# A change to a kernel

A Trainium2 kernel in raw Bass. Each change is traced through the code before it is run; then its result is given, and at the end why.

## The kernel

This version passes the check below. Parts that the changes do not touch are left out, as marked.

~~~python
from contextlib import ExitStack
from itertools import islice, zip_longest
import concourse.bass as bass
from concourse import mybir
F32 = mybir.dt.float32
F32R = mybir.dt.float32r
ALU = mybir.AluOpType
ACT = mybir.ActivationFunctionType
AX_X = mybir.AxisListType.X
P = 128
PAIR = 2
RING = 3
RB = 64
# ... lines 14 to 19 left out
def seq(per, pair, k):
    return pair * per + k
def f32(ap):
    return ap.bitcast(F32)
def build(nc, T, out):
    x_d, cond_d = T["x"], T["cond_2048"]
    B, S, D = x_d.shape
    TE = cond_d.shape[1]
    NP = B // PAIR
    C = D // P
    H0, H1 = 8, 16
    HC = H1 // C
    D0, D1 = D // H0, D // H1
# ... lines 33 to 39 stand in the diff
            return root.enter_context(nc.semaphore(name))
        def sb(ctx, name, shape, dt=F32):
            return ctx.enter_context(nc.sbuf_tensor(name, shape, dt))
        ps = [root.enter_context(nc.psum_tensor(f"bank{i}", [P, 512], F32)) for i in range(8)]
        w_hi = sb(root, "w_hi", [P, 4, C, D], F32R)
        w_lo = sb(root, "w_lo", [P, 4, C, D], F32R)
        ident = sb(root, "ident", [P, P])
        ones = sb(root, "ones", [RB, P], F32R)
        bias_rows = sb(root, "bias_rows", [RB, 3, D], F32R)
        half_gain = sb(root, "half_gain", [P, 2, C, B])
# ... lines 50 to 57 stand in the diff
        at = 0
        for name in ("L0_cond_ln_w", "L0_cond_ln_b", "L0_cond_ln2_w", "L0_cond_ln2_b", "L0_cond_b_emb",
                     "L1_cond_norm_w", "L1_cond_norm_b", "L1_cond_sb_norm_w", "L1_cond_sb_norm_b",
                     "L1_cond_emb_b", "L1_cond_q_b", "L1_cond_k_b"):
            n = T[name].shape[0] // P
            vec_rows[name] = (at, n)
            at += n
        n_vec = at
# ... lines 66 to 115 stand in the diff
        for name, (r, n) in vec_rows.items():
            loads.append((vec_in[r:r + n, :], T[name].rearrange("(c p) -> c p", p=P)))
        block = ctx.enter_context(nc.Block())
        @block.sync
# ... lines 120 to 130 stand in the diff
            nc.gpsimd.memset(ident[:], 0.0).then_inc(zeroed, 1)
            pool.wait_ge(zeroed, 1)
            nc.gpsimd.affine_select(out=ident[:], in_=ident[:], compare_op=ALU.not_equal, fill=1.0, base=0,
                                    pattern=[[-1, P]], channel_multiplier=1).then_inc(ident_ready, 1)
# ... lines 135 to 140 stand in the diff
            nc.scalar.activation(cond_tanh[:], cond[:], ACT.Tanh, scale=0.5).then_inc(tanh_ready, 1)
            act.wait_ge(vec_ps, 1)
            nc.scalar.activation(vec[:, 0:n_vec], ps[0][:, 0:n_vec], ACT.Copy).then_inc(vec_ready, 1)
            act.wait_ge(mask_ps, 1)
# ... lines 145 to 155 stand in the diff
            dve.wait_ge(mask_step, 2)
            nc.vector.reduce_max(mask_top[:], mask_term[:], AX_X).then_inc(mask_step, 1)
            dve.wait_ge(mask_step, 3)
            for n in range(2):
                last = nc.vector.tensor_scalar(mask_term[:, n, :], mask_term[:, n, :], mask_top[:, n:n + 1], None,
                                               ALU.subtract)
            last.then_inc(mask_step, 1)
            dve.wait_ge(mask_step, 4)
# ... lines 164 to 178 stand in the diff
                    last = nc.vector.tensor_scalar(shift[:, n, c, :], ps[4 + n][:, (C + c) * B:(C + c + 1) * B],
                                                   vcol(be, C + c), None, ALU.add)
                last.then_inc(emb_step, 1)
# ... lines 182 to 189 left out
                nc.vector.tensor_scalar(half_shift[:, n], shift[:, n], 0.5, None, ALU.mult).then_inc(emb_step, 1)
        @block.tensor
        def _(pe):
            pe.wait_ge(ident_ready, 1)
            pe.wait_ge(small_in, 16 * len(loads))
            nc.tensor.transpose(ps[0][:, 0:n_vec], vec_in[:], ident[0:n_vec, 0:n_vec]).then_inc(vec_ps, 1)
# ... lines 196 to 248 stand in the diff
                                                    vec[:, off + c:off + c + 1], start=(c == 0), stop=(c == C - 1))
                else:
                    for c in range(C):
                        last = nc.tensor.matmul(ps[n][0:1, :], vec[:, off + c:off + c + 1], raw[n][:, c, :],
                                                start=(c == 0), stop=(c == C - 1))
# ... lines 254 to 297 stand in the diff
        yield nc.tensor.matmul(bank[:, :], a_hi[:, c, b, :], w_hi[:, m, c, :], start=False, stop=False)
        yield nc.tensor.matmul(bank[:, :], a_lo[:, c, b, :], w_hi[:, m, c, :], start=False, stop=False)
        yield nc.tensor.matmul(bank[:, :], a_hi[:, c, b, :], w_lo[:, m, c, :], start=False, stop=(c == C - 1))
# ... lines 301 to 305 left out
        last = nc.tensor.matmul(dst, w_lo[:, m, c, fs], a_hi[:, c], start=False, stop=(c == C - 1))
    return last
def run(steps):
    last = None
    for last in steps:
# ... lines 311 to 313 left out
    for _ in islice(zip_longest(one, other), n):
        pass
def bodies(eng, NP, body):
    body(0, True, True, False)
    with eng.Fori(1, NP - 2) as i:
# ... lines 319 to 326 stand in the diff
    DV = P + 1
    DY = P + HB
    xr = sb(ctx, "xr", [P, RING, PAIR, D])
    xn = sb(ctx, "xn", [P, PAIR, D])
    xT_hi = sb(ctx, "xT_hi", [P, C, PAIR, P], F32R)
    xT_lo = sb(ctx, "xT_lo", [P, C, PAIR, P], F32R)
# ... lines 333 to 349 left out
    stats = sb(ctx, "stats", [P, PAIR, 6])
# ... lines 351 to 353 left out
    ve = sb(ctx, "ve", [P, PAIR])
    ve_y = sb(ctx, "ve_y", [P, PAIR])
    rstd = sb(ctx, "rstd", [P, PAIR])
# ... lines 357 to 365 stand in the diff
    block = ctx.enter_context(nc.Block())
# ... lines 367 to 379 stand in the diff
                sp.dma_start(x1_d[prev * PAIR + b], x1[:, b]).then_inc(s["stored"], 16)
            sp.wait_ge(s["stored"], seq(16 * PAIR, prev, 16 * PAIR))
        def body(i, first, more, last):
# ... lines 383 to 389 stand in the diff
    @block.gpsimd
    def _(pool):
        nc.gpsimd.memset(f32(mask_rows[:]), 1.0).then_inc(s["rows_preset"], 1)
        def inverse_root(n, var, e, to, var_eps_sem, rstd_sem, pair):
            nc.gpsimd.tensor_tensor(e[:], var[:, :, 1], eps[:], ALU.add).then_inc(var_eps_sem, 1)
            pool.wait_ge(var_eps_sem, seq(1, pair, 1))
            nc.gpsimd.tensor_tensor(to[:], e[:], neg_half[:], ALU.pow).then_inc(rstd_sem, 1)
        def end(prev):
            pool.wait_ge(s["y_var"], seq(1, prev, 1))
            inverse_root(0, mv_y, ve_y, rstd_y, s["y_var_eps"], s["y_rstd"], prev)
            nc.gpsimd.tensor_copy(gains[:, 0], half_gain[:, 0, :, bass.ds(prev * PAIR, PAIR)])
            nc.gpsimd.tensor_copy(gains[:, 1], half_shift[:, 0, :, bass.ds(prev * PAIR, PAIR)]).then_inc(s["gains"], 1)
        def norm(pair):
            pool.wait_ge(s["var"], seq(1, pair, 1))
            inverse_root(1, mv, ve, rstd, s["var_eps"], s["rstd"], pair)
        def low_parts(prev):
            for b in range(PAIR):
                pool.wait_ge(s["h_hi"], seq(PAIR, prev, b + 1))
                nc.gpsimd.tensor_tensor(h_lo[:, :, b, :], hs[:, b], f32(h_hi[:, :, b, :]),
                                        ALU.subtract).then_inc(s["h_lo"], 1)
        norm(0)
        def body(i, first, more, last):
            if not first:
                end(i - 1)
            if not last:
                norm(i + 1)
            if not first:
                low_parts(i - 1)
        bodies(pool, NP, body)
        end(NP - 1)
        low_parts(NP - 1)
    @block.vector
    def _(dve):
        nc.vector.memset(v[:], 1.0)
        nc.vector.memset(att[:], 0.0).then_inc(s["preset"], 1)
        dve.wait_ge(s["preset"], 1)
# ... lines 426 to 432 stand in the diff
            nc.vector.tensor_copy(seen[:], eps[:, 0:1])
            for b in range(PAIR):
                last = nc.vector.bn_aggr(mv[:, b], stats[:, b])
            last.then_inc(s["var"], 1)
        def norm(pair, slot):
            dve.wait_ge(s["rstd"], seq(1, pair, 1))
            for b in range(PAIR):
                nc.vector.tensor_scalar(xn[:, b], xr[:, slot, b], mv[:, b, 0:1], rstd[:, b:b + 1], ALU.subtract,
                                        ALU.mult).then_inc(s["xn"], 1)
        def x_low(pair, banks):
            for b in range(PAIR):
                dve.wait_ge(s["xT_hi"], seq(PAIR, pair, b + 1))
                nc.vector.tensor_tensor(xT_lo[:, :, b, :], banks[b][:, :].rearrange("p (c t) -> p c t", c=C),
                                        f32(xT_hi[:, :, b, :]), ALU.subtract).then_inc(s["xT_lo"], 1)
        def end_norm(prev):
            dve.wait_ge(s["y_rstd"], seq(1, prev, 1))
            for b in range(PAIR):
                nc.vector.tensor_scalar(z[:, b], z[:, b], mv_y[:, b, 0:1], rstd_y[:, b:b + 1], ALU.subtract,
                                        ALU.mult).then_inc(s["z"], 1)
# ... lines 452 to 558 left out
    def _(act):
        def x_high(pair, banks):
            for b in range(PAIR):
                act.wait_ge(s["xT_ps"], seq(PAIR, pair, b + 1))
                nc.scalar.activation(xT_hi[:, :, b, :], banks[b][:, :].rearrange("p (c t) -> p c t", c=C),
                                     ACT.Copy).then_inc(s["xT_hi"], 1)
        def key_exps(i):
            for j in range(2):
                act.wait_ge(s["k_neg"], seq(2, i, j + 1))
                for c in (2 * j, 2 * j + 1):
                    for b in range(PAIR):
                        at = (c - 2 * j) * PAIR * P + b * P
# ... lines 571 to 581 left out
        def h_high(prev):
            for b in range(PAIR):
                act.wait_ge(s["silu"], seq(PAIR, prev, b + 1))
                nc.scalar.activation(h_hi[:, :, b, :], hs[:, b], ACT.Copy).then_inc(s["h_hi"], 1)
        def values(i, b):
            act.wait_ge(s["v_ps"], seq(PAIR, i, b + 1))
            nc.scalar.activation(v[:, b, :, 0:P], ps[4 + b][:, :].rearrange("p (c d) -> p c d", c=C), ACT.Copy,
                                 scale=mask_now[:, b:b + 1]).then_inc(s["v"], 1)
        def query_T(i):
            for b in range(PAIR):
                act.wait_ge(s["q_tr"], seq(PAIR, i, b + 1))
                nc.scalar.activation(qT[:, b], ps[(6, 4)[b]][:, :].rearrange("p (c t) -> p c t", c=C),
                                     ACT.Copy).then_inc(s["qT"], 1)
        act.wait_ge(s["preset"], 2)
        x_high(0, (ps[2], ps[3]))
        def body(i, first, more, last):
            nc.scalar.activation(mask_now[:], mask_col[:, 0, bass.ds(i * PAIR, PAIR)], ACT.Copy)\
                .then_inc(s["masks"], 1)
# ... lines 600 to 603 left out
            act.wait_ge(s["masks"], seq(1, i, 1))
# ... lines 605 to 611 left out
        bodies(act, NP, body)
        tanhs(NP - 1)
        h_high(NP - 1)
# ... lines 615 to 621 stand in the diff
                for c in range(C):
                    last = nc.tensor.transpose(ps[2 + b][:, c * P:(c + 1) * P], xn[:, b, c * P:(c + 1) * P], ident[:])
                last.then_inc(s["xT_ps"], 1)
# ... lines 625 to 630 left out
        def out_rows(prev):
            for b in range(PAIR):
                pe.wait_ge(s["h_lo"], seq(PAIR, prev, b + 1))
                run(project_rows(nc, w_hi, w_lo, O, h_hi, h_lo, b, ps[b], C, ones,
                                 bias_rows[:, BO, :])).then_inc(s["o_ps"], 1)
        x_transposed(0)
        def body(i, first, more, last):
# ... lines 638 to 644 stand in the diff
                    done.then_inc(s["kT_ps"], 1)
            if not first:
                pe.wait_ge(s["y"], seq(PAIR, i - 1, PAIR))
            for b in range(PAIR):
                run(project_rows(nc, w_hi, w_lo, Q, xT_hi, xT_lo, b, ps[2 + b], C, ones,
                                 bias_rows[:, BQ, :])).then_inc(s["q_ps"], 1)
            if not first:
                z_transposed(i - 1)
            for b in range(PAIR):
                run(project_rows(nc, w_hi, w_lo, V, xT_hi, xT_lo, b, ps[4 + b], C, ones,
                                 bias_rows[:, BV, :])).then_inc(s["v_ps"], 1)
# ... lines 656 to 658 left out
            for b in range(PAIR):
                pe.wait_ge(s["q_exp"], seq(PAIR, i, b + 1))
                pe.wait_ge(s["v"], seq(PAIR, i, b + 1 if b == 0 else PAIR))
                for c in range(C):
                    done = nc.tensor.transpose(ps[(6, 4)[b]][:, c * P:(c + 1) * P], q_exp[:, b, c * P:(c + 1) * P],
                                               ident[:])
                done.then_inc(s["q_tr"], 1)
                for c in range(C):
                    done = nc.tensor.transpose(ps[(7, 5)[b]][:, c * P:(c + 1) * P], k_exp[:, c, b, :], ident[:])
# ... lines 668 to 670 left out
            for b in range(PAIR):
# ... lines 672 to 676 left out
                for c in range(C):
                    done = nc.tensor.matmul(ps[banks[c // 2]][:, (c % 2) * DV:(c % 2 + 1) * DV], k_rows[:, b, c, :],
# ... lines 679 to 682 left out
            for b in range(PAIR):
                banks = ((4, 5), (2, 3))[b]
                pe.wait_ge(s["att"], seq(PAIR, i, b + 1))
                for c in range(C):
                    done = nc.tensor.matmul(ps[banks[c // 2]][:, (c % 2) * DY:(c % 2 + 1) * DY], qT[:, b, c, :],
# ... lines 688 to 692 left out
def layer1(nc, ctx, sem, sb, ps, x1_d, out, w_hi, w_lo, ident, ones, bias_rows, qk_bias,
# ... lines 694 to 696 left out
    DV = DH + 1
# ... lines 698 to 700 left out
    xn = sb(ctx, "xn1", [P, PAIR, D])
    xT_hi = sb(ctx, "xT_hi1", [P, C, PAIR, P], F32R)
    xT_lo = sb(ctx, "xT_lo1", [P, C, PAIR, P], F32R)
# ... lines 704 to 719 left out
    stats = sb(ctx, "stats1", [P, PAIR, 6])
# ... lines 721 to 725 left out
    rstd = sb(ctx, "rstd1", [P, PAIR])
# ... lines 727 to 736 left out
    QK_BANKS = ((2, 3), (0, 1))
# ... lines 738 to 745 left out
    block = ctx.enter_context(nc.Block())
    @block.sync
    def _(sp):
        sp.wait_ge(s["preset"], 2)
        def load(pair, slot):
            sp.dma_start(xr[:, slot], x1_d[bass.ds(pair * PAIR, PAIR)].rearrange("b t d -> t b d")).then_inc(s["x_in"], 16)
        load(0, 0)
        load(1, 1)
        def restack(i, first):
# ... lines 755 to 761 stand in the diff
                rows = slice(DH * a, DH * a + DH)
                for r, (q, k) in enumerate(((Q_HI, K_HI), (Q_LO, K_HI), (Q_HI, K_LO))):
                    sp.dma_start(f32(stack[DH * r:DH * r + DH, :, a]),
                                 f32(parts[rows, q:k + 1:k - q])).then_inc(s["stack"], 16)
        def shift(i, b):
            sp.wait_ge(s["top_T"], seq(PAIR, i, b + 1))
            sp.dma_start(f32(stack[ROW_SHIFT:ROW_SHIFT + 1, 0, :, :, b, :]).rearrange("o a c t -> o (a c) t"),
                         f32(top_T[:, b, :])).then_inc(s[f"shift{b}"], 16)
        def store(prev, b):
            sp.wait_ge(s["out"], seq(PAIR, prev + 1, b + 1))
            sp.dma_start(out[prev * PAIR + b], y_out[:, b]).then_inc(s["stored"], 16)
        def body(i, first, more, last):
# ... lines 774 to 778 left out
            if not first:
                store(i - 1, 1)
                sp.wait_ge(s["stored"], seq(16 * PAIR, i - 1, 16 * PAIR))
# ... lines 782 to 789 left out
    def _(pool):
        nc.gpsimd.memset(f32(stack[ROW_MASK:ROW_MASK + 3]), 1.0).then_inc(s["preset"], 1)
        def end_rstd(prev, b):
            pool.wait_ge(s["y_var"], seq(PAIR, prev, b + 1))
            nc.gpsimd.tensor_tensor(ve_y[:, b:b + 1], mv_y[:, b, 1:2], eps[:, 0:1], ALU.add).then_inc(s["y_var_eps"], 1)
            pool.wait_ge(s["y_var_eps"], seq(PAIR, prev, b + 1))
            nc.gpsimd.tensor_tensor(rstd_y[:, b:b + 1], ve_y[:, b:b + 1], neg_half[:, 0:1],
                                    ALU.pow).then_inc(s["y_rstd"], 1)
        def end_gains(prev):
            nc.gpsimd.tensor_copy(gains[:, 0], half_gain[:, 1, :, bass.ds(prev * PAIR, PAIR)])
            nc.gpsimd.tensor_copy(gains[:, 1], half_shift[:, 1, :, bass.ds(prev * PAIR, PAIR)]).then_inc(s["gains"], 1)
        def norm(pair):
            pool.wait_ge(s["var"], seq(1, pair, 1))
            nc.gpsimd.tensor_tensor(ve[:], mv[:, :, 1], eps[:], ALU.add).then_inc(s["var_eps"], 1)
            pool.wait_ge(s["var_eps"], seq(1, pair, 1))
            nc.gpsimd.tensor_tensor(rstd[:], ve[:], neg_half[:], ALU.pow).then_inc(s["rstd"], 1)
        def low_part(prev, b):
            pool.wait_ge(s["h_hi"], seq(PAIR, prev, b + 1))
            nc.gpsimd.tensor_tensor(h_lo[:, :, b, :], hs[:, b], f32(h_hi[:, :, b, :]), ALU.subtract).then_inc(s["h_lo"], 1)
        norm(0)
        def body(i, first, more, last):
            if not last:
                norm(i + 1)
            if not first:
                end_rstd(i - 1, 0)
                end_gains(i - 1)
                low_part(i - 1, 0)
                end_rstd(i - 1, 1)
                low_part(i - 1, 1)
        bodies(pool, NP, body)
        end_rstd(NP - 1, 0)
        end_gains(NP - 1)
        end_rstd(NP - 1, 1)
        low_part(NP - 1, 0)
        low_part(NP - 1, 1)
    @block.vector
    def _(dve):
# ... lines 827 to 846 left out
        def qk_low(i, n):
            for c in range(C):
                if c % 2 == 0:
                    dve.wait_ge(s["qk_hi"], seq(2 * C, i, (1 - n) * C + c + 2))
                at = (c % 2) * PAIR * P
# ... lines 852 to 855 left out
        def maxima(i, b, banks):
            for j in banks:
                dve.wait_ge(s["s_ps"], seq(PAIR * C, i, b * C + j + 1))
                nc.vector.tensor_reduce(top[:, b, :].rearrange("p (a c) -> p a c", c=C)[:, :, j],
                                        ps[S_BANKS[j]][:, :].rearrange("p (h t) -> p h t", h=HB), AX_X, ALU.max,
                                        negate=True).then_inc(s["top"], 1)
# ... lines 862 to 896 left out
        def body(i, first, more, last):
# ... lines 898 to 914 left out
            maxima(i, 0, (2,))
            if not first:
                end_silu(i - 1, 1)
# ... lines 918 to 927 stand in the diff
        for b in range(PAIR):
            end_outputs(NP - 1, b)
            end_norm(NP - 1, b)
# ... lines 931 to 935 left out
    def _(act):
        def x_high(pair, b):
            act.wait_ge(s["xT_ps"], seq(PAIR, pair, b + 1))
            nc.scalar.activation(xT_hi[:, :, b, :], ps[X_BANKS[b]][:, :].rearrange("p (c t) -> p c t", c=C),
                                 ACT.Copy).then_inc(s["xT_hi"], 1)
        def qk_high(i, n, chunks):
            for c in chunks:
                if c % 2 == 0:
                    act.wait_ge(s["qk_ps"], seq(C, i, (1 - n) * 2 + c // 2 + 1))
                at = (c % 2) * PAIR * P
# ... lines 946 to 954 left out
        def values(i, b, first):
# ... lines 956 to 958 left out
            nc.scalar.activation(v[:, b, :, 0:DH], ps[V_BANKS[b]][:, :].rearrange("p (h d) -> p h d", h=H), ACT.Copy,
                                 scale=mask_now[:, b:b + 1]).then_inc(s["v"], 1)
        def gate(prev, b):
# ... lines 962 to 964 left out
            for c in range(C):
                last = nc.scalar.activation(g[:, b, c, :], ps[Z_BANKS[b]][:, c * P:(c + 1) * P], ACT.Identity,
                                            scale=gains[:, 0, c, b:b + 1], bias=gains[:, 1, c, b:b + 1])
# ... lines 968 to 971 left out
        def h_high(prev, b):
            act.wait_ge(s["silu"], seq(PAIR, prev, b + 1))
            nc.scalar.activation(h_hi[:, :, b, :], hs[:, b], ACT.Copy).then_inc(s["h_hi"], 1)
        def shift_out(i, b):
            act.wait_ge(s["top_ps"], seq(PAIR, i, b + 1))
            nc.scalar.activation(top_T[:, b, :], ps[T_BANKS[b]][0:H, 0:P], ACT.Copy).then_inc(s["top_T"], 1)
        act.wait_ge(s["preset"], 2)
        x_high(0, 0)
        x_high(0, 1)
        def body(i, first, more, last):
            nc.scalar.activation(mask_now[:], mask_col[:, 1, bass.ds(i * PAIR, PAIR)], ACT.Copy).then_inc(s["masks"], 1)
# ... lines 983 to 988 left out
            qk_high(i, 0, range(C))
            act.wait_ge(s["masks"], seq(1, i, 1))
            values(i, 0, first)
# ... lines 992 to 1008 stand in the diff
        exps(NP - 1, 0)
        exps(NP - 1, 1)
        for b in range(PAIR):
# ... lines 1012 to 1016 left out
    def _(pe):
        pe.wait_ge(s["preset"], 2)
        def x_transposed(pair, b, first):
            pe.wait_ge(s["xn"], seq(PAIR, pair, b + 1))
            if not first:
                pe.wait_ge(s["y"], seq(PAIR, pair - 2, PAIR))
            for c in range(C):
                last = nc.tensor.transpose(ps[X_BANKS[b]][:, c * P:(c + 1) * P], xn[:, b, c * P:(c + 1) * P], ident[:])
            last.then_inc(s["xT_ps"], 1)
# ... lines 1026 to 1030 left out
        def out_rows(prev, b):
            pe.wait_ge(s["h_lo"], seq(PAIR, prev, b + 1))
            done = None
# ... lines 1034 to 1037 left out
        def projected(i, n, chunks):
            for f in chunks:
                dst = ps[QK_BANKS[n][f // 2]][:, (f % 2) * PAIR * P:(f % 2 + 1) * PAIR * P]
                done = project_features(nc, w_hi, w_lo, n, f, xT_hi, xT_lo, dst, C, True)
                if f % 2:
                    done.then_inc(s["qk_ps"], 1)
        def value_rows(i, b):
            pe.wait_ge(s["qk_lo"], seq(2 * C, i, 2 * (b + 1)))
            done = None
# ... lines 1047 to 1094 left out
        def body(i, first, more, last):
            pe.wait_ge(s["xT_lo"], seq(PAIR, i, PAIR))
# ... lines 1097 to 1111 left out
            if not last:
                x_transposed(i + 1, 0, first)
            run(scores(i, 0, (3,)))
            out0 = () if first else out_rows(i - 1, 0)
# ... lines 1116 to 1125 stand in the diff
        bodies(pe, NP, body)
        for b in range(PAIR):
            weight_scores(NP - 1, b)
# ... lines 1129 to 1155 left out
~~~

## The check

Each version is built for the chip and then run in the instruction-level simulator with its race detector on. The run must end, and the outputs must be finite and agree with the reference within bounds. A version can fail by a data race, a semaphore race, a deadlock, NaN or inf, wrong values, a read of memory that it has not written, or a refusal by the build. The simulator fills memory that was never written with NaN and refuses most reads of bytes that still belong to an earlier tile.

## Change 1, to the kernel above

~~~diff
--- before.py
+++ after.py
@@ -33,7 +33,7 @@
     KE = TE // P
     assert S == P and D1 == 32 and D0 == 64 and NP > 4
     x1_d = nc.dram_tensor("x_between_layers", [B, S, D], F32).ap()
-    mask_d = nc.dram_tensor("mask_parts", [2, B, S], F32).ap()
+    mask_d = nc.dram_tensor("mask_parts", [2, 2, B, S], F32).ap()
     root = ExitStack()
     with root:
         def sem(name):
@@ -50,8 +50,7 @@
         half_shift = sb(root, "half_shift", [P, 2, C, B])
         vec = sb(root, "vec", [P, 64])
         mask_col = sb(root, "mask_col", [P, 2, B])
-        mask_hi = sb(root, "mask_hi", [B, 2, P], F32R)
-        mask_lo = sb(root, "mask_lo", [B, 2, P], F32R)
+        qk_bias = sb(root, "qk_bias", [P, 2, C])
         eps = sb(root, "eps", [P, 2])
         neg_half = sb(root, "neg_half", [P, 2])
         vec_rows = {}
@@ -66,50 +65,75 @@
         def vcol(name, c):
             r = vec_rows[name][0] + c
             return vec[:, r:r + 1]
-        setup_common(nc, T, sem, sb, ps, ident, ones, half_gain, half_shift, vec, vec_rows, n_vec, vcol,
-                     mask_col, mask_hi, mask_lo, mask_d, eps, neg_half, B, D, C, KE)
+        mats = [[("L0_cond_Wq", "L0_cond_bq"), ("L0_cond_Wk", "L0_cond_bk"), ("L0_cond_Wv", "L0_cond_bv"),
+                 ("L0_cond_W_out", "L0_cond_b_out")],
+                [("L1_cond_q_w", "L1_cond_q_b"), ("L1_cond_k_w", "L1_cond_k_b"), ("L1_cond_v_w", "L1_cond_v_b"),
+                 ("L1_cond_out_w", "L1_cond_out_b")]]
+        raw1_in = [sem(f"raw1_in{n}") for n in range(4)]
+        with ExitStack() as both:
+            raw1 = [sb(both, f"raw1_{n}", [P, C, D]) for n in range(4)]
+            with ExitStack() as ctx:
+                key_bias = sb(ctx, "key_bias", [P, D], F32R)
+                setup(nc, mats[0], T, sem, sb, ps, ident, ones, w_hi, w_lo, bias_rows, key_bias, half_gain,
+                      half_shift, vec, vec_rows, n_vec, vcol, mask_col, mask_d, eps, neg_half, B, D, C, KE)
+                layer0(nc, ctx, sem, sb, ps, x_d, x1_d, w_hi, w_lo, ident, ones, bias_rows, key_bias,
+                       half_gain, half_shift, mask_col, mask_d, eps, neg_half,
+                       [T[w] for w, _ in mats[1]], raw1, raw1_in, B, NP, D, C, H0, D0)
+            second_weights(nc, mats[1], T, sem, sb, ps, w_hi, w_lo, raw1, raw1_in, bias_rows, qk_bias, vec,
+                           vec_rows, vcol, D, C)
         with ExitStack() as ctx:
-            key_bias = sb(ctx, "key_bias", [P, D], F32R)
-            mask_rows = sb(ctx, "mask_rows", [P, B * P], F32R)
-            setup_weights(nc, 0, [("L0_cond_Wq", "L0_cond_bq"), ("L0_cond_Wk", "L0_cond_bk"),
-                                  ("L0_cond_Wv", "L0_cond_bv"), ("L0_cond_W_out", "L0_cond_b_out")],
-                          "L0_cond_ln_w", "L0_cond_ln_b", T, sem, sb, ps, w_hi, w_lo, bias_rows, vec, vec_rows,
-                          vcol, D, C, key_bias=key_bias)
-            layer0(nc, ctx, sem, sb, ps, x_d, x1_d, w_hi, w_lo, ident, ones, bias_rows, key_bias, mask_rows,
-                   half_gain, half_shift, mask_col, mask_hi, mask_lo, eps, neg_half, B, NP, D, C, H0, D0)
-        with ExitStack() as ctx:
-            qk_bias = sb(ctx, "qk_bias", [P, 2, C])
-            setup_weights(nc, 1, [("L1_cond_q_w", "L1_cond_q_b"), ("L1_cond_k_w", "L1_cond_k_b"),
-                                  ("L1_cond_v_w", "L1_cond_v_b"), ("L1_cond_out_w", "L1_cond_out_b")],
-                          "L1_cond_norm_w", "L1_cond_norm_b", T, sem, sb, ps, w_hi, w_lo, bias_rows, vec, vec_rows,
-                          vcol, D, C, qk_bias=qk_bias)
             layer1(nc, ctx, sem, sb, ps, x1_d, out, w_hi, w_lo, ident, ones, bias_rows, qk_bias,
                    half_gain, half_shift, mask_col, mask_d, eps, neg_half, B, NP, D, C, HC, H1, D1)
-def setup_common(nc, T, sem, sb, ps, ident, ones, half_gain, half_shift, vec, vec_rows, n_vec, vcol,
-                 mask_col, mask_hi, mask_lo, mask_d, eps, neg_half, B, D, C, KE):
+def high_part(nc, w_hi, raw, n, C, gain):
+    if gain is None:
+        return nc.scalar.activation(w_hi[:, n], raw[n][:], ACT.Copy)
+    for c in range(C):
+        last = nc.scalar.activation(w_hi[:, n, c, :], raw[n][:, c, :], ACT.Copy, scale=gain(c))
+    return last
+def low_part_of(nc, w_hi, w_lo, raw, n, C, gain):
+    if gain is None:
+        return nc.vector.tensor_tensor(w_lo[:, n], raw[n][:], f32(w_hi[:, n]), ALU.subtract)
+    for c in range(C):
+        last = nc.vector.scalar_tensor_tensor(w_lo[:, n, c, :], raw[n][:, c, :], gain(c), f32(w_hi[:, n, c, :]),
+                                              ALU.mult, ALU.subtract)
+    return last
+def setup(nc, mats, T, sem, sb, ps, ident, ones, w_hi, w_lo, bias_rows, key_bias, half_gain, half_shift,
+          vec, vec_rows, n_vec, vcol, mask_col, mask_d, eps, neg_half, B, D, C, KE):
     with ExitStack() as ctx:
         vec_in = sb(ctx, "vec_in", [n_vec, P])
         mask_in = sb(ctx, "mask_in", [B, 2, P])
         mask_term = sb(ctx, "mask_term", [B, 2, P])
         mask_top = sb(ctx, "mask_top", [B, 2])
+        mask_hi = sb(ctx, "mask_hi", [B, 2, P], F32R)
+        mask_lo = sb(ctx, "mask_lo", [B, 2, P], F32R)
         cond = sb(ctx, "cond", [B, KE * P])
-        cond_half = sb(ctx, "cond_half", [B, KE * P])
         cond_tanh = sb(ctx, "cond_tanh", [B, KE * P])
-        cond_silu = sb(ctx, "cond_silu", [B, KE * P])
         cond_T = sb(ctx, "cond_T", [P, KE, B])
-        w_emb = [sb(ctx, f"w_emb{n}", [P, KE, 2 * D]) for n in range(2)]
+        raw = [sb(ctx, f"raw0_{n}", [P, C, D]) for n in range(4)]
+        bias_in = sb(ctx, "bias_in0", [1, 4, D])
+        EMB_RING = 2
+        w_emb = sb(ctx, "w_emb", [P, EMB_RING, KE, D])
         one_scale = sb(ctx, "one_scale", [P, 2, C, B])
         shift = sb(ctx, "shift", [P, 2, C, B])
         small_in = sem("small_in")
-        emb_in = [sem("emb_in0"), sem("emb_in1")]
-        zeroed = sem("zeroed")
+        bias_loaded = sem("bias_loaded0")
+        raw_in = [sem(f"raw_in0_{n}") for n in range(4)]
+        emb_in = sem("emb_in")
+        zeroed, cleared = sem("zeroed"), sem("cleared0")
         ident_ready = sem("ident_ready")
         consts_ready = sem("consts_ready")
         vec_ps, vec_ready = sem("vec_ps"), sem("vec_ready")
         mask_ps, mask_step, mask_out = sem("mask_ps"), sem("mask_step"), sem("mask_out")
         tanh_ready, cond_step = sem("tanh_ready"), sem("cond_step")
         cond_ps, cond_ready = sem("cond_ps"), sem("cond_ready")
+        bias_ps, bias_step, split = sem("bias_ps0"), sem("bias_step0"), sem("split0")
         emb_ps, emb_step = sem("emb_ps"), sem("emb_step")
+        BIAS_BANKS = (3, 6, 7)
+        off = vec_rows["L0_cond_ln_b"][0]
+        bias_to = [(bias_rows[0:1, 0, :], bias_rows[32:33, 0, :]), (key_bias[0:1, :], key_bias[32:33, :]),
+                   (bias_rows[0:1, 1, :], bias_rows[32:33, 1, :]), (bias_rows[0:1, 2, :], bias_rows[32:33, 2, :])]
+        def gain(n):
+            return None if n == 3 else lambda c: vcol("L0_cond_ln_w", c)
         loads = [(cond[:], T["cond_2048"]),
                  (mask_in[:, 0, :], T["mask_BxSx1_fk1"].rearrange("b s o -> b (s o)")),
                  (mask_in[:, 1, :], T["mask_BxS_ff1"])]
@@ -120,11 +144,20 @@
         def _(sp):
             for dst, src in loads:
                 sp.dma_start(dst, src).then_inc(small_in, 16)
-            for n, name in enumerate(("L0_cond_W_emb", "L1_cond_emb_w")):
-                sp.dma_start(w_emb[n][:], T[name].rearrange("(k p) n -> p k n", p=P)).then_inc(emb_in[n], 16)
+            for n, (w, b) in enumerate(mats):
+                sp.dma_start(raw[n][:], T[w].rearrange("(c p) n -> p c n", p=P)).then_inc(raw_in[n], 16)
+            for n, (w, b) in enumerate(mats):
+                sp.dma_start(bias_in[:, n, :], T[b].rearrange("(o d) -> o d", o=1)).then_inc(bias_loaded, 16)
+            for q in range(4):
+                name = ("L0_cond_W_emb", "L1_cond_emb_w")[q // 2]
+                if q >= EMB_RING:
+                    sp.wait_ge(emb_ps, q - EMB_RING + 1)
+                sp.dma_start(w_emb[:, q % EMB_RING],
+                             T[name][:, (q % 2) * D:(q % 2 + 1) * D].rearrange("(k p) n -> p k n", p=P))\
+                    .then_inc(emb_in, 16)
             sp.wait_ge(mask_step, 6)
             for n, part in enumerate((mask_hi, mask_lo)):
-                sp.dma_start(mask_d[n], f32(part[:, 1, :])).then_inc(mask_out, 16)
+                sp.dma_start(mask_d[:, n].rearrange("l b t -> b l t"), f32(part[:])).then_inc(mask_out, 16)
             sp.wait_ge(mask_out, 32)
         @block.gpsimd
         def _(pool):
@@ -135,6 +168,11 @@
             nc.gpsimd.memset(eps[:], EPS)
             nc.gpsimd.memset(neg_half[:], -0.5)
             nc.gpsimd.memset(f32(ones[:]), 1.0).then_inc(consts_ready, 1)
+            nc.gpsimd.memset(f32(bias_rows[:]), 0.0).then_inc(cleared, 1)
+            nc.gpsimd.memset(f32(key_bias[:]), 0.0).then_inc(cleared, 1)
+            pool.wait_ge(cleared, 2)
+            nc.gpsimd.memset(f32(key_bias[64:65, :]), 1.0)
+            nc.gpsimd.memset(f32(key_bias[96:97, :]), 1.0).then_inc(cleared, 1)
         @block.scalar
         def _(act):
             act.wait_ge(small_in, 16 * len(loads))
@@ -145,11 +183,17 @@
             nc.scalar.activation(mask_col[:], ps[1][:, 0:2 * B].rearrange("p (l b) -> p l b", l=2), ACT.Copy)
             act.wait_ge(cond_ps, 1)
             nc.scalar.activation(cond_T[:], ps[2][:, 0:KE * B].rearrange("p (k b) -> p k b", k=KE),
-                                 ACT.Copy).then_inc(cond_ready, 1)
+                                 ACT.Copy, scale=0.5).then_inc(cond_ready, 1)
+            act.wait_ge(vec_ready, 1)
+            for n in range(4):
+                act.wait_ge(raw_in[n], 16)
+                high_part(nc, w_hi, raw, n, C, gain(n)).then_inc(split, 1)
         @block.vector
         def _(dve):
             dve.wait_ge(small_in, 16 * len(loads))
-            nc.vector.tensor_scalar(cond_half[:], cond[:], 0.5, None, ALU.mult).then_inc(cond_step, 1)
+            dve.wait_ge(tanh_ready, 1)
+            nc.vector.scalar_tensor_tensor(cond_tanh[:], cond_tanh[:], 1.0, cond[:], ALU.add,
+                                           ALU.mult).then_inc(cond_step, 1)
             nc.vector.tensor_scalar(mask_term[:], mask_in[:], -1.0, 1.0, ALU.mult, ALU.add).then_inc(mask_step, 1)
             dve.wait_ge(mask_step, 1)
             nc.vector.tensor_scalar(mask_term[:], mask_term[:], BIG, None, ALU.mult).then_inc(mask_step, 1)
@@ -164,15 +208,27 @@
             nc.vector.tensor_copy(mask_hi[:], mask_term[:]).then_inc(mask_step, 1)
             dve.wait_ge(mask_step, 5)
             nc.vector.tensor_tensor(mask_lo[:], mask_term[:], f32(mask_hi[:]), ALU.subtract).then_inc(mask_step, 1)
-            dve.wait_ge(tanh_ready, 1)
-            dve.wait_ge(cond_step, 1)
-            nc.vector.scalar_tensor_tensor(cond_silu[:], cond_tanh[:], 1.0, cond_half[:], ALU.add,
-                                           ALU.mult).then_inc(cond_step, 1)
             dve.wait_ge(vec_ready, 1)
+            for n in range(4):
+                dve.wait_ge(split, n + 1)
+                low_part_of(nc, w_hi, w_lo, raw, n, C, gain(n))
+            dve.wait_ge(bias_loaded, 64)
+            dve.wait_ge(cleared, 3)
+            for n in range(3):
+                dve.wait_ge(bias_ps, n + 1)
+                last = nc.vector.tensor_tensor(bias_in[:, n, :], ps[BIAS_BANKS[n]][0:1, :], bias_in[:, n, :], ALU.add)
+            last.then_inc(bias_step, 1)
+            dve.wait_ge(bias_step, 1)
+            for n, (hi, lo) in enumerate(bias_to):
+                last = nc.vector.tensor_copy(hi, bias_in[:, n, :])
+            last.then_inc(bias_step, 1)
+            dve.wait_ge(bias_step, 2)
+            for n, (hi, lo) in enumerate(bias_to):
+                nc.vector.tensor_tensor(lo, bias_in[:, n, :], f32(hi), ALU.subtract)
             for n, pre in enumerate((("L0_cond_b_emb", "L0_cond_ln2_w", "L0_cond_ln2_b"),
                                      ("L1_cond_emb_b", "L1_cond_sb_norm_w", "L1_cond_sb_norm_b"))):
                 be, gw, gb = pre
-                dve.wait_ge(emb_ps, n + 1)
+                dve.wait_ge(emb_ps, 2 * n + 2)
                 for c in range(C):
                     nc.vector.tensor_scalar(one_scale[:, n, c, :], ps[4 + n][:, c * B:(c + 1) * B], vcol(be, c),
                                             1.0, ALU.add, ALU.add)
@@ -196,53 +252,46 @@
             for n in range(2):
                 last = nc.tensor.transpose(ps[1][:, n * B:(n + 1) * B], mask_in[:, n, :], ident[0:B, 0:B])
             last.then_inc(mask_ps, 1)
-            pe.wait_ge(cond_step, 2)
+            pe.wait_ge(cond_step, 1)
             for k in range(KE):
-                last = nc.tensor.transpose(ps[2][:, k * B:(k + 1) * B], cond_silu[:, k * P:(k + 1) * P],
+                last = nc.tensor.transpose(ps[2][:, k * B:(k + 1) * B], cond_tanh[:, k * P:(k + 1) * P],
                                            ident[0:B, 0:B])
             last.then_inc(cond_ps, 1)
+            pe.wait_ge(vec_ready, 1)
+            for n in range(3):
+                pe.wait_ge(raw_in[n], 16)
+                for c in range(C):
+                    last = nc.tensor.matmul(ps[BIAS_BANKS[n]][0:1, :], vec[:, off + c:off + c + 1], raw[n][:, c, :],
+                                            start=(c == 0), stop=(c == C - 1))
+                last.then_inc(bias_ps, 1)
             pe.wait_ge(cond_ready, 1)
-            for n in range(2):
-                pe.wait_ge(emb_in[n], 16)
-                for f in range(2 * C):
+            for q in range(4):
+                pe.wait_ge(emb_in, 16 * (q + 1))
+                for f in range(C):
+                    at = ((q % 2) * C + f) * B
                     for k in range(KE):
-                        last = nc.tensor.matmul(ps[4 + n][:, f * B:(f + 1) * B], w_emb[n][:, k, f * P:(f + 1) * P],
-                                                cond_T[:, k, :], start=(k == 0), stop=(k == KE - 1))
+                        last = nc.tensor.matmul(ps[4 + q // 2][:, at:at + B],
+                                                w_emb[:, q % EMB_RING, k, f * P:(f + 1) * P], cond_T[:, k, :],
+                                                start=(k == 0), stop=(k == KE - 1))
                 last.then_inc(emb_ps, 1)
-def setup_weights(nc, layer, mats, lnw, lnb, T, sem, sb, ps, w_hi, w_lo, bias_rows, vec, vec_rows, vcol, D, C,
-                  key_bias=None, qk_bias=None):
+def second_weights(nc, mats, T, sem, sb, ps, w_hi, w_lo, raw, raw_in, bias_rows, qk_bias, vec, vec_rows, vcol, D, C):
     with ExitStack() as ctx:
-        raw = [sb(ctx, f"raw{layer}_{n}", [P, C, D]) for n in range(4)]
-        bias_in = sb(ctx, f"bias_in{layer}", [1, 4, D])
-        bias_f = sb(ctx, f"bias_f{layer}", [1, 4, D])
-        raw_in = [sem(f"raw_in{layer}_{n}") for n in range(4)]
-        bias_loaded = sem(f"bias_loaded{layer}")
-        bias_ps = sem(f"bias_ps{layer}")
-        cleared = sem(f"cleared{layer}")
-        bias_step = sem(f"bias_step{layer}")
-        folded, split = sem(f"folded{layer}"), sem(f"split{layer}")
-        off = vec_rows[lnb][0]
-        rows_of = {0: 0, 2: 1, 3: 2}
+        bias_in = sb(ctx, "bias_in1", [1, 2, D])
+        bias_loaded = sem("bias_loaded1")
+        bias_ps, bias_step, split = sem("bias_ps1"), sem("bias_step1"), sem("split1")
+        off = vec_rows["L1_cond_norm_b"][0]
+        def gain(n):
+            return None if n == 3 else lambda c: vcol("L1_cond_norm_w", c)
         block = ctx.enter_context(nc.Block())
         @block.sync
         def _(sp):
-            for n, (w, b) in enumerate(mats):
+            for n, (w, b) in enumerate(mats[2:]):
                 sp.dma_start(bias_in[:, n, :], T[b].rearrange("(o d) -> o d", o=1)).then_inc(bias_loaded, 16)
-            for n, (w, b) in enumerate(mats):
-                sp.dma_start(raw[n][:], T[w].rearrange("(c p) n -> p c n", p=P)).then_inc(raw_in[n], 16)
-        @block.gpsimd
-        def _(pool):
-            nc.gpsimd.memset(f32(bias_rows[:]), 0.0).then_inc(cleared, 1)
-            if key_bias is not None:
-                nc.gpsimd.memset(f32(key_bias[:]), 0.0).then_inc(cleared, 1)
-                pool.wait_ge(cleared, 2)
-                nc.gpsimd.memset(f32(key_bias[64:65, :]), 1.0)
-                nc.gpsimd.memset(f32(key_bias[96:97, :]), 1.0).then_inc(cleared, 1)
         @block.tensor
         def _(pe):
             for n in range(3):
                 pe.wait_ge(raw_in[n], 16)
-                if qk_bias is not None and n < 2:
+                if n < 2:
                     for f in range(C):
                         for c in range(C):
                             last = nc.tensor.matmul(ps[n][:, f:f + 1], raw[n][:, c, f * P:(f + 1) * P],
@@ -254,44 +303,26 @@
                 last.then_inc(bias_ps, 1)
         @block.scalar
         def _(act):
-            for n in range(4):
-                act.wait_ge(folded, n + 1)
-                nc.scalar.activation(w_hi[:, n], raw[n][:], ACT.Copy).then_inc(split, 1)
+            for n in (1, 0, 2, 3):
+                act.wait_ge(raw_in[n], 16)
+                high_part(nc, w_hi, raw, n, C, gain(n)).then_inc(split, 1)
         @block.vector
         def _(dve):
-            dve.wait_ge(bias_loaded, 64)
-            dve.wait_ge(cleared, 3 if key_bias is not None else 1)
-            done = 0
-            for n in range(4):
+            for n in range(2):
+                dve.wait_ge(bias_ps, n + 1)
+                r = vec_rows[mats[n][1]][0]
+                nc.vector.tensor_tensor(qk_bias[:, n, :], ps[n][:, 0:C], vec[:, r:r + C], ALU.add)
+            for k, n in enumerate((1, 0, 2, 3)):
                 dve.wait_ge(raw_in[n], 16)
-                if qk_bias is not None and n < 2:
-                    dve.wait_ge(bias_ps, n + 1)
-                    r = vec_rows[mats[n][1]][0]
-                    nc.vector.tensor_tensor(qk_bias[:, n, :], ps[n][:, 0:C], vec[:, r:r + C], ALU.add)
-                else:
-                    if n < 3:
-                        dve.wait_ge(bias_ps, n + 1)
-                        nc.vector.tensor_tensor(bias_f[:, n, :], ps[n][0:1, :], bias_in[:, n, :],
-                                                ALU.add).then_inc(bias_step, 1)
-                    else:
-                        nc.vector.tensor_copy(bias_f[:, n, :], bias_in[:, n, :]).then_inc(bias_step, 1)
-                    hi, lo = ((key_bias[0:1, :], key_bias[32:33, :]) if n == 1 else
-                              (bias_rows[0:1, rows_of[n], :], bias_rows[32:33, rows_of[n], :]))
-                    done += 1
-                    dve.wait_ge(bias_step, done)
-                    nc.vector.tensor_copy(hi, bias_f[:, n, :]).then_inc(bias_step, 1)
-                    done += 1
-                    dve.wait_ge(bias_step, done)
-                    nc.vector.tensor_tensor(lo, bias_f[:, n, :], f32(hi), ALU.subtract)
-                for c in range(C):
-                    if n < 3:
-                        last = nc.vector.tensor_scalar(raw[n][:, c, :], raw[n][:, c, :], vcol(lnw, c), None, ALU.mult)
-                if n < 3:
-                    last.then_inc(folded, 1)
-                else:
-                    nc.vector.tensor_copy(raw[n][:], raw[n][:]).then_inc(folded, 1)
-                dve.wait_ge(split, n + 1)
-                nc.vector.tensor_tensor(w_lo[:, n], raw[n][:], f32(w_hi[:, n]), ALU.subtract)
+                dve.wait_ge(split, k + 1)
+                low_part_of(nc, w_hi, w_lo, raw, n, C, gain(n))
+            dve.wait_ge(bias_loaded, 32)
+            dve.wait_ge(bias_ps, 3)
+            nc.vector.tensor_tensor(bias_in[:, 0, :], ps[2][0:1, :], bias_in[:, 0, :], ALU.add).then_inc(bias_step, 1)
+            dve.wait_ge(bias_step, 1)
+            nc.vector.tensor_copy(bias_rows[0:1, 1:3, :], bias_in[:]).then_inc(bias_step, 1)
+            dve.wait_ge(bias_step, 2)
+            nc.vector.tensor_tensor(bias_rows[32:33, 1:3, :], bias_in[:], f32(bias_rows[0:1, 1:3, :]), ALU.subtract)
 def project_rows(nc, w_hi, w_lo, m, a_hi, a_lo, b, bank, C, ones, bias):
     yield nc.tensor.matmul(bank[:, :], ones[:], bias, start=True, stop=False)
     for c in range(C):
@@ -319,8 +350,8 @@
         body(i, False, True, False)
     body(NP - 2, False, False, False)
     body(NP - 1, False, False, True)
-def layer0(nc, ctx, sem, sb, ps, x_d, x1_d, w_hi, w_lo, ident, ones, bias_rows, key_bias, mask_rows,
-           half_gain, half_shift, mask_col, mask_hi, mask_lo, eps, neg_half, B, NP, D, C, H, DH):
+def layer0(nc, ctx, sem, sb, ps, x_d, x1_d, w_hi, w_lo, ident, ones, bias_rows, key_bias,
+           half_gain, half_shift, mask_col, mask_d, eps, neg_half, next_w, next_raw, next_in, B, NP, D, C, H, DH):
     Q, K, V, O = range(4)
     BQ, BV, BO = range(3)
     HB = 2
@@ -357,9 +388,10 @@
     rstd_y = sb(ctx, "rstd_y", [P, PAIR])
     gains = sb(ctx, "gains", [P, 2, C, PAIR])
     mask_now = sb(ctx, "mask_now", [P, PAIR])
+    mask_rows = sb(ctx, "mask_rows", [P, RING, PAIR * P], F32R)
     seen = sb(ctx, "seen", [P, 1])
     s = {n: sem("l0_" + n) for n in (
-        "preset", "rows_preset", "rows_in", "masks", "x_in", "stats", "var", "var_eps", "rstd", "xn", "xT_ps", "xT_hi", "xT_lo",
+        "preset", "rows_preset", "masks", "x_in", "stats", "var", "var_eps", "rstd", "xn", "xT_ps", "xT_hi", "xT_lo",
         "kT_ps", "k_neg", "k_exp", "q_ps", "q_max", "q_less", "q_exp", "v_ps", "v", "q_tr", "k_tr", "qT", "k_rows",
         "att_ps", "k_sum", "att", "y_ps", "q_sum", "y", "y_stats", "y_var", "y_var_eps", "y_rstd", "z", "z_ps", "gains",
         "g", "tanh", "silu", "h_hi", "h_lo", "o_ps", "x1", "stored")}
@@ -367,13 +399,16 @@
     @block.sync
     def _(sp):
         sp.wait_ge(s["rows_preset"], 1)
-        for r, part in ((64, mask_hi), (96, mask_lo)):
-            sp.dma_start(f32(mask_rows[r:r + 1, :]).rearrange("o (b t) -> o b t", t=P), f32(part[:, 0, :]))\
-                .then_inc(s["rows_in"], 16)
         def load(pair, slot):
             sp.dma_start(xr[:, slot], x_d[bass.ds(pair * PAIR, PAIR)].rearrange("b t d -> t b d")).then_inc(s["x_in"], 16)
+            for n, r in enumerate((64, 96)):
+                sp.dma_start(f32(mask_rows[r:r + 1, slot, :]),
+                             mask_d[0, n, bass.ds(pair * PAIR, PAIR)].rearrange("b t -> (b t)").unsqueeze(0))\
+                    .then_inc(s["x_in"], 16)
         load(0, 0)
         load(1, 1)
+        for w, dst, arrived in zip(next_w, next_raw, next_in):
+            sp.dma_start(dst[:], w.rearrange("(c p) n -> p c n", p=P)).then_inc(arrived, 16)
         def store(prev):
             for b in range(PAIR):
                 sp.wait_ge(s["x1"], seq(PAIR, prev, b + 1))
@@ -383,7 +418,7 @@
             if not first:
                 store(i - 1)
             if more:
-                sp.wait_ge(s["x_in"], seq(16, i, 32))
+                sp.wait_ge(s["x_in"], seq(48, i, 96))
                 load(i + 2, (i + 2) % RING)
         bodies(sp, NP, body)
         store(NP - 1)
@@ -426,7 +461,7 @@
         nc.vector.memset(att[0:64, :, :, P:P + 1], 1.0)
         nc.vector.memset(att[64:128, :, :, P + 1:P + 2], 1.0).then_inc(s["preset"], 1)
         def row_stats(pair, slot):
-            dve.wait_ge(s["x_in"], seq(16, pair, 16) if not isinstance(pair, int) or pair > 0 else 32)
+            dve.wait_ge(s["x_in"], seq(48, pair, 48) if not isinstance(pair, int) or pair > 0 else 96)
             for b in range(PAIR):
                 nc.vector.bn_stats(stats[:, b], xr[:, slot, b]).then_inc(s["stats"], 1)
             dve.wait_ge(s["stats"], seq(PAIR, pair, PAIR))
@@ -615,7 +650,6 @@
     @block.tensor
     def _(pe):
         pe.wait_ge(s["preset"], 2)
-        pe.wait_ge(s["rows_in"], 32)
         def x_transposed(pair):
             for b in range(PAIR):
                 pe.wait_ge(s["xn"], seq(PAIR, pair, b + 1))
@@ -638,7 +672,7 @@
             pe.wait_ge(s["xT_lo"], seq(PAIR, i, PAIR))
             for f in range(C):
                 dst = ps[f // 2][:, (f % 2) * PAIR * P:(f % 2 + 1) * PAIR * P]
-                nc.tensor.matmul(dst, key_bias[:, f * P:(f + 1) * P], mask_rows[:, bass.ds(i * (PAIR * P), PAIR * P)],
+                nc.tensor.matmul(dst, key_bias[:, f * P:(f + 1) * P], mask_rows[:, i % RING, :],
                                  start=True, stop=False)
                 done = project_features(nc, w_hi, w_lo, K, f, xT_hi, xT_lo, dst, C, False)
                 if f % 2:
@@ -755,7 +789,7 @@
             if not first:
                 sp.wait_ge(s["w_ps"], seq(PAIR * C, i - 1, PAIR * C))
             sp.dma_start(f32(stack[ROW_MASK:ROW_MASK + 2, 1]).rearrange("r a c b t -> r (a c) (b t)"),
-                         mask_d[:, bass.ds(i * PAIR, PAIR)].rearrange("r b t -> r (b t)").unsqueeze(1)
+                         mask_d[1, :, bass.ds(i * PAIR, PAIR)].rearrange("r b t -> r (b t)").unsqueeze(1)
                          .broadcast_to([2, H, PAIR * P])).then_inc(s["stack"], 16)
             sp.wait_ge(s["qk_lo"], seq(2 * C, i, 2 * C))
             for a in range(HC):
@@ -918,10 +952,9 @@
             maxima(i, 0, (3,))
             if not first:
                 end_add(i - 1, (i - 1) % RING, 0)
-            maxima(i, 1, (0, 1))
             if not last:
                 x_low(i + 1, 1)
-            maxima(i, 1, (2, 3))
+            maxima(i, 1, range(C))
             if not first:
                 end_add(i - 1, (i - 1) % RING, 1)
         bodies(dve, NP, body)
@@ -992,17 +1025,17 @@
             if not first:
                 gate(i - 1, 0)
                 tanh(i - 1, 0)
+                h_high(i - 1, 0)
             values(i, 1, first)
-            if not first:
-                h_high(i - 1, 0)
             if not last:
                 x_high(i + 1, 0)
             if not first:
                 gate(i - 1, 1)
                 tanh(i - 1, 1)
+            if not last:
+                x_high(i + 1, 1)
+            if not first:
                 h_high(i - 1, 1)
-            if not last:
-                x_high(i + 1, 1)
             shift_out(i, 0)
             shift_out(i, 1)
         bodies(act, NP, body)
@@ -1116,10 +1149,10 @@
             run(islice(out0, 5))
             if not first:
                 z_transposed(i - 1, 1)
+            if not last:
+                x_transposed(i + 1, 1, first)
             woven(out0, scores(i, 1, range(C)))
             shift_row(i, 0, last)
-            if not last:
-                x_transposed(i + 1, 1, first)
             if not first:
                 run(out_rows(i - 1, 1))
             shift_row(i, 1, last)
~~~

### Trace

1. The hunks, in order.
- `mask_d` grows to `[2, 2, B, S]`. `mask_hi`/`mask_lo` move into `setup`, and `qk_bias` moves to the root.
- `setup` replaces the common and first weight setups. `raw1` and `raw1_in` wrap `setup`, `layer0` and `second_weights`.
- `cond_half` and `cond_silu` go. `w_emb` becomes a ring of two slots `[P, 2, KE, D]`, and `emb_in` becomes one semaphore.
- SP loads `raw`, `bias_in` and four `w_emb` pieces, and stores both mask layers.
- Pool gains the bias clears, and ACT gains `high_part`.
- DVE gains an in-place silu, the low parts and the biases. PE gains bias matmuls into banks 3, 6, 7 and an embedding loop over q = 0..3 into banks 4, 5.
- `second_weights` uses `raw1`, order (1, 0, 2, 3), and banks 0 to 2.
- `layer0`: `mask_rows` becomes a ring of three slots, `x_in` counts 48 per pair, `rows_in` goes, and `raw1` is prefetched.
- `layer1`: `mask_d[1, ...]` is read; DVE, ACT and PE steps are reordered.

2. Mask layout. SP writes `mask_d[:, n]` as `l b t -> b l t` from `[B, 2, P]`, so dim 0 is the layer and dim 1 is hi/lo. Layer 0 reads `mask_d[0, n, ...]` into rows 64 and 96; layer 1 reads `mask_d[1, :, ...]`, two rows hi then lo. Layer 0 is `mask_in[:, 0, :]`, the fk1 mask, and layer 1 is ff1, as before. `sp.wait_ge(mask_out, 32)` closes both stores before that block ends.

3. Silu. ACT writes tanh(cond/2) into `cond_tanh`; DVE waits `tanh_ready` 1 and writes (tanh+1)·cond in place; PE waits `cond_step` 1; the `cond_T` copy scales by 0.5. The product is cond·sigmoid(cond). `cond_step` now has one increment, and its only printed wait is 1.

4. Embedding loop, SP side. For q = 0 the DMA goes to slot 0 and adds 16 to `emb_in`. For q = 1 the test `q >= EMB_RING` is false, so SP issues the DMA to slot 1 at once, also adding 16 to the same `emb_in`. For q = 2 SP waits `emb_ps` 1, then refills slot 0; for q = 3 it waits `emb_ps` 2, then refills slot 1. Overwriting is safe: `emb_ps` n+1 rises on the last matmul of piece n, and the Trainium skill's TensorE page states that matmuls complete in program order.

5. Embedding loop, PE side. `pe.wait_ge(emb_in, 16 * (q + 1))` asks 16 at q = 0, 32 at q = 1, 48 at q = 2, 64 at q = 3. Question: can 16 be reached with piece 0 incomplete? Both DMAs are outstanding together, and nothing makes SP wait for piece 0 before it issues piece 1. Each adds 1 per participating DMA engine as that engine finishes. The Trainium skill's page "DMA: Bandwidth & Descriptors" warns that two DMAs in flight on one semaphore let such a wait pass early, and wants one semaphore per in-flight slot. A value of 16 can be, for example, 10 from piece 0 and 6 from piece 1. PE would then read `w_emb[:, 0, ...]` while piece 0 still writes it. No other wait covers it: `cond_ready`, `vec_ready` and `raw_in` say nothing of `w_emb`.

6. The later trips have the same shape. Once `emb_ps` reaches 1, piece 2 is issued, and piece 1 may still be in flight, so `emb_in >= 32` can take increments of both. At q = 2, piece 3 can be out together with piece 2 under 48. Only the last wait, 64, is a full total. The removed code had `emb_in[n]`, one semaphore for each load. This is a wait that different increments can meet.

7. Are the other shared semaphores different? `small_in` is awaited at `16 * len(loads)`, the total. `bias_loaded` is awaited at 64 for four loads and 32 for two. `raw_in[n]` and `raw1_in[n]` have one DMA each. None has the flaw.

8. `x_in` in `layer0`. One load makes 3 × 16 = 48. `load(0, 0)` and `load(1, 1)` are both out, and `row_stats` for pair 0 waits 96, the total; pair 1 also waits 96. At i = 0 SP waits 96 before load 2; at i = 5 it waits 5·48 + 96 = 336 = 7·48, so loads 0 to 6 have landed before load 7. After that only one load is out, and its wait 48·(pair+1) is again a total. No partial wait here.

9. `mask_rows` ring. Load i+2 writes slot (i+2) % 3, which pair i−1 used. SP first runs `store(i - 1)`, waiting `x1` of pair i−1, which follows that pair's output matmuls, later on PE than its key matmuls. First reads of the slot: PE waits `xT_lo`, which chains back through `xn` and `rstd` to `row_stats` and `x_in`, so dropping `rows_in` leaves the two row DMAs covered. The 1.0 filling precedes them by `rows_preset`.

10. First weights. ACT waits `vec_ready` and `raw_in[n]`; DVE waits `split` n+1; PE reads `raw[n]` only. Nothing writes `raw` after its load, so the old in-place fold hazard is gone. Biases: DVE waits `cleared` 3, `bias_loaded` 64 and each `bias_ps`, then `bias_step` 1 and 2 between dependent steps.

11. Second weights. `split` counts follow k, matching ACT's order (1, 0, 2, 3). `bias_in[:, 0]` is the value bias and `[:, 1]` the output bias, and they go to rows 1 and 2 of `bias_rows`. The other rows keep their zeros from `setup`.

12. Space. KE cannot be formed from the printed shapes: KE = 16 would already make the old `w_emb` 128 KiB beside 64 KiB of `w_hi`/`w_lo` and 32 KiB of cond buffers, so the passing kernel must have a smaller KE. No total can be formed.

13. Layer 1 order. PE now transposes b = 1 before `scores(i, 1, ...)`; ACT's `x_high(i + 1, 1)` precedes `h_high(i - 1, 1)`; DVE's `x_low(i + 1, 1)` precedes `maxima(i, 1, range(C))`. In that order transposition and copy need no later score, and no cycle shows. The bank tables and several waits are left out, so bank reuse is not decided here.

14. Weighing. The `emb_in` wait is met in the first block, before either layer runs, and SP issues pieces 0 and 1 back to back with no wait between, so the ambiguity exists on every schedule. The early read of `w_emb` would be its consequence, a data race in the same place, but the wait itself is the primary fault. The forecast is a semaphore race on `emb_in`.

Verdict before the run: it fails with a semaphore race (chance of passing: 8 in 100).

### Result

The version failed with a semaphore race.

~~~text
SemaphoreRace: PE (I-255) waits for semaphore $110 emb_in >= 16, which can be met by SP (I-75) (incremented it to 16) and also by SP (I-76) (incremented it to 32): on hardware the wait may pass after either.
~~~

## Trying a fix

Steps 5 and 6 found it: PE's `emb_in >= 16` can be met by SP's I-75 (to 16) or I-76 (to 32), the loads of pieces 0 and 1. Each ring slot needs its own semaphore, counted by use of the slot; the ring itself stays.

~~~diff
--- before.py
+++ after.py
@@ -119,5 +119,5 @@
         bias_loaded = sem("bias_loaded0")
         raw_in = [sem(f"raw_in0_{n}") for n in range(4)]
-        emb_in = sem("emb_in")
+        emb_in = [sem(f"emb_in{n}") for n in range(EMB_RING)]
         zeroed, cleared = sem("zeroed"), sem("cleared0")
         ident_ready = sem("ident_ready")
@@ -155,5 +155,5 @@
                 sp.dma_start(w_emb[:, q % EMB_RING],
                              T[name][:, (q % 2) * D:(q % 2 + 1) * D].rearrange("(k p) n -> p k n", p=P))\
-                    .then_inc(emb_in, 16)
+                    .then_inc(emb_in[q % EMB_RING], 16)
             sp.wait_ge(mask_step, 6)
             for n, part in enumerate((mask_hi, mask_lo)):
@@ -267,5 +267,5 @@
             pe.wait_ge(cond_ready, 1)
             for q in range(4):
-                pe.wait_ge(emb_in, 16 * (q + 1))
+                pe.wait_ge(emb_in[q % EMB_RING], 16 * (q // EMB_RING + 1))
                 for f in range(C):
                     at = ((q % 2) * C + f) * B
~~~

Slot 0 gets 16 from piece 0 and 32 from piece 2, and piece 2 is issued only after `emb_ps` 1, which follows PE's wait for 16; slot 1 does likewise with `emb_ps` 2. No wait then has two ways to be met. One more semaphore is taken. The main risk is a fault that the stop in the first block hid, most likely in the reordered `layer1`, whose bank tables are left out. Chance of passing: 77 in 100.

The patched version passed the check.

The run confirms the cause: with one semaphore per slot the check passes; this version was not run on a chip. The patch cures the fault. It adds no wait, so loads of both slots may still be outstanding together, and it costs one semaphore; of the change, only the merging of `emb_in` into one semaphore is given up. The feared second fault in the reordered `layer1` did not show. The printed code shows no other place to mend.

## Why change 1 failed

The deciding rule is in the message and on the Trainium skill's DMA page: two DMAs in flight on one semaphore can pass a partial wait early; the page advises one semaphore per in-flight slot. Before the change `emb_in[n]` protected these lines, one semaphore per load, each awaited at 16. A chip could be harmed: the page records stale reads on trn2 from this arithmetic. This kernel on a chip: not run.

The trace in hindsight. The forecast was right, and by the real cause: step 5, resting on step 4's finding that SP does not wait before piece 1. Step 6's waits for 32 and 48 are not named by the message, but follow from the same code, and the patch mends them too.

Step 11 is false at "The other rows keep their zeros from `setup`". Counting rows as that step does, index 0 of `bias_rows` holds layer 0's query bias, written in partitions 0 and 32 through `bias_to`; only the partitions outside 0 and 32 keep zeros.

Steps 12 and 13 met unprinted shapes and left-out lines. The pass of the patched version shows that the space holds, and in the simulator that layer 1's new order holds.

To carry over. When separate DMA semaphores are merged into one running count, check that the next DMA on it is issued only after the wait for the earlier total has passed, or after the increments that this wait counts have all arrived, as SP's own wait on `x_in` ensures in step 8. If neither holds, a partial total does not say which DMA landed.
